# A change to a kernel

A Trainium2 kernel in raw Bass. Each change is traced through the code before it is run; then its result is given, and at the end why.

## The inputs

From the reference program:

~~~python
kernel_name = 'mk_prb_d2_jaxref_r8_39d868'
~~~

The reference program's inputs, by name, type and shape:

~~~text
L0_attn_hidden_states: float32 [4, 1024, 128]
L0_attn_mu0: float32 [128]
L0_attn_W_x0: float32 [160, 128]
L0_attn_W_x2: float32 [128, 160]
L0_attn_x_bias: float32 [5, 128]
L0_attn_W_r: float32 [64, 128]
L0_attn_W_w1: float32 [64, 128]
L0_attn_W_w2: float32 [64, 64]
L0_attn_b_w2: float32 [64]
L0_attn_W_k: float32 [64, 128]
L0_attn_W_v: float32 [128, 128]
L0_attn_W_g: float32 [128, 128]
L0_attn_bonus: float32 [4, 16]
L0_attn_gn_weight: float32 [128]
L0_attn_gn_bias: float32 [128]
L0_attn_W_o: float32 [128, 128]
L0_ffn_Wm: float32 [128, 128]
L0_ffn_bm: float32 [128]
L0_ffn_expert_emb: float32 [16, 16]
L0_ffn_W1: float32 [16, 16, 64]
L0_ffn_b1: float32 [16, 64]
L0_ffn_W2: float32 [16, 64, 16]
L0_ffn_b2: float32 [16, 16]
L0_ffn_Wo: float32 [128, 128]
L0_ffn_bo: float32 [128]
L1_attn_Wc_down: float32 [128, 64]
L1_attn_Wq_up: float32 [64, 128]
L1_attn_Wkv_up: float32 [64, 16]
L1_attn_Wc_proj: float32 [128, 128]
L1_ffn_norm_w: float32 [128]
L1_ffn_router_w: float32 [128, 8]
L1_ffn_w1: float32 [8, 128, 256]
L1_ffn_w3: float32 [8, 128, 256]
L1_ffn_w2: float32 [8, 256, 128]
~~~

## The kernel

This version passes the check below. Parts that the changes do not touch are left out, as marked.

~~~python
from contextlib import ExitStack
import concourse.bass as bass
from concourse import mybir
F32 = mybir.dt.float32
BF16 = mybir.dt.bfloat16
U32 = mybir.dt.uint32
ALU = mybir.AluOpType
ACT = mybir.ActivationFunctionType
AX = mybir.AxisListType.X
P = 128
NB, T, HID = 4, 1024, 128
N = NB * T
TILE = 512
NT = N // TILE
PITCH = TILE + 1
CH = 128
# ... lines 17 to 24 left out
class Kit:
# ... lines 26 to 30 left out
    def sb(self, name, shape, dt=F32, ctx=None):
        return (ctx or self.ctx).enter_context(self.nc.sbuf_tensor(name, shape, dt))
    def ps(self, name, shape=(P, TILE), ctx=None, dt=F32):
        return (ctx or self.ctx).enter_context(self.nc.psum_tensor(name, list(shape), dt))
    def sem(self, name):
        return self.ctx.enter_context(self.nc.semaphore(name))
# ... lines 37 to 67 left out
class Normalise:
# ... lines 69 to 73 left out
    def stage(self, name, c, src, dst, gather, eps, centre=None, last=None, gain=None):
# ... lines 75 to 80 left out
        s.wide = [k.ps(f"{name}_wide{g}", ctx=c) for g in range(4)]
# ... lines 82 to 85 left out
        s.src, s.dst, s.gather, s.eps, s.centre, s.last, s.gain = src, dst, gather, eps, centre, last, gain
        return s
    def tensor(self, s):
        E, e = self.k.nc.tensor, self.k.pe
# ... lines 90 to 119 left out
    def vector(self, s):
        V, v = self.k.nc.vector, self.k.dve
        for i in range(NT // 4):
# ... lines 123 to 129 left out
            for g in range(4):
# ... lines 131 to 133 left out
                if s.gain is None:
                    V.tensor_tensor(s.dst(t), what, s.wide[g][:, :], ALU.mult).then_inc(self.scaled, 1)
                else:
                    V.scalar_tensor_tensor(s.dst(t), what, s.gain, s.wide[g][:, :], ALU.mult, ALU.mult).then_inc(self.scaled, 1)
# ... lines 138 to 157 left out
class Moe0Prepare:
# ... lines 159 to 164 left out
        sb = lambda name, width=TILE, dt=F32: k.sb(f"mp_{name}", [P, width], dt, ctx=c)
# ... lines 166 to 168 left out
    def tensor(self):
        E, e, w, up = self.k.nc.tensor, self.k.pe, self.w, self.up
        for i, t in enumerate(ORDER):
# ... lines 172 to 186 left out
            for m in range(NC):
                p = E.transpose(up[n][:, 0, m * CH:(m + 1) * CH], self.one[:, m * CH:(m + 1) * CH], w("ident"))
# ... lines 189 to 226 left out
    def vector(self):
        V, v, step, up = self.k.nc.vector, self.k.dve, self.step, self.up
        by_group = lambda t: t[:, :].rearrange("p (g e) -> p g e", e=FE)
        wide = lambda t: t[:, :].unsqueeze(2).broadcast_to([P, TILE // FE, FE])
        logits, one, rest, eq = by_group(self.logits), by_group(self.one), by_group(self.rest), by_group(self.eq)
        order = self.w("descending", 0, FE).unsqueeze(1).broadcast_to([P, TILE // FE, FE])
        for i in range(NT):
# ... lines 234 to 236 left out
            V.tensor_reduce(self.peak[:, :], logits, AX, ALU.max).then_inc(step, 1)
# ... lines 238 to 245 left out
            V.tensor_reduce(self.place[:, :], eq, AX, ALU.max).then_inc(step, 1)
# ... lines 247 to 254 left out
            V.scalar_tensor_tensor(rest, one, -3e38, logits, ALU.mult, ALU.add).then_inc(step, 1)
# ... lines 256 to 259 left out
            V.tensor_reduce(self.peak2[:, :], rest, AX, ALU.max).then_inc(step, 1)
# ... lines 261 to 268 left out
            V.tensor_reduce(self.place[:, :], eq, AX, ALU.max).then_inc(step, 1)
# ... lines 270 to 280 left out
            V.tensor_reduce(self.sum[:, :], logits, AX, ALU.add).then_inc(step, 1)
# ... lines 282 to 288 left out
        S, s, up = self.k.nc.sync, self.k.sp, self.up
# ... lines 290 to 337 left out
        sb = lambda name, shape, dt=F32: k.sb(f"m0_{name}", shape, dt, ctx=c)
# ... lines 339 to 347 left out
        S, s, slots = self.k.nc.sync, self.k.sp, self.TERM_SLOTS
# ... lines 349 to 355 left out
        S, s, slots = self.k.nc.sync, self.k.sp, self.SHARE_SLOTS
# ... lines 357 to 366 left out
        E, e, slots = self.k.nc.tensor, self.k.pe, self.TERM_SLOTS
# ... lines 368 to 385 left out
        E, e = self.k.nc.tensor, self.k.pe
# ... lines 387 to 394 left out
        E, e = self.k.nc.tensor, self.k.pe
# ... lines 396 to 414 left out
        V, v, slots = self.k.nc.vector, self.k.dve, self.SHARE_SLOTS
# ... lines 416 to 452 left out
KD, NH, DK, DV = 64, 4, 16, 32
# ... lines 454 to 491 left out
class Recurrence:
# ... lines 493 to 501 left out
        sb = lambda name, *shape: k.sb(f"rw_{name}", [P, *shape], ctx=c)
# ... lines 503 to 519 left out
        self.add, self.state = sb("add", NC, CH), sb("state", NC, CH)
# ... lines 521 to 530 left out
    def bank(self, use, it):
        return self.banks[self.n(use, it) % 2]
# ... lines 533 to 538 left out
    def empties(self, use, it):
        return self.read[self.n(use, it) % 2], 1
# ... lines 541 to 550 left out
    def carrier(self, bank):
        ident = self.k.bf["ident"]
        self.k.nc.tensor.matmul(bank[:, 0:1], ident, ident[:, 0:1], start=True, stop=True)
    def tensor_mus(self, it, i):
        E, e = self.k.nc.tensor, self.k.pe
# ... lines 556 to 560 left out
        E, e = self.k.nc.tensor, self.k.pe
# ... lines 562 to 571 left out
    def tensor(self):
        E, e, w = self.k.nc.tensor, self.k.pe, self.w
        e.wait_ge(self.zeroed, 4)
        for it in range(NT // 2):
# ... lines 576 to 660 left out
            for n in range(NC):
                p = E.transpose(b[:, n * CH:(n + 1) * CH], self.gs[:, n * CH:(n + 1) * CH], w("ident"))
# ... lines 663 to 673 left out
            for s in range(2):
# ... lines 675 to 681 left out
                for n in range(NC):
# ... lines 683 to 685 left out
                    for h in range(NH):
                        p = E.matmul(b[DV * h:DV * h + DV, cols], self.val[s][:, n * CH + DV * h:n * CH + DV * h + DV],
                                     self.full[:, NC * s + n, h, :], start=False, stop=True, skip_group_check=True)
                p.then_inc(self.filled, 1)
    def tensor_project(self, it, i, weight, use):
        E, e = self.k.nc.tensor, self.k.pe
# ... lines 692 to 698 left out
    def scalar(self):
        A, a, w = self.k.nc.scalar, self.k.act, self.w
        a.wait_ge(self.zeroed, 4)
        for it in range(NT // 2):
            for s in range(2):
                yield self.at(it, f"low{s}", SCALAR_LAG)
                for x in range(2):
                    a.wait_ge(*self.full_(f"low{s}{x}", it))
                    A.activation(self.low[s][x][:, :], self.bank(f"low{s}{x}", it)[:, :], ACT.Tanh).then_inc(*self.empties(f"low{s}{x}", it))
            yield self.at(it, "hid", SCALAR_LAG)
            for s in range(2):
# ... lines 710 to 712 left out
                A.activation(self.hidden[s][:, :], self.bank(f"hid{s}", it)[:, :], ACT.Tanh).then_inc(*self.empties(f"hid{s}", it))
# ... lines 714 to 716 left out
            A.activation(self.key[:, :], self.bank("key", it)[:, :], ACT.Copy).then_inc(*self.empties("key", it))
# ... lines 718 to 721 left out
            A.activation(self.rate[:, :], self.bank("rate", it)[:, :], ACT.Exp, bias=w("bw2")).then_inc(*self.empties("rate", it))
# ... lines 723 to 726 left out
            A.activation(self.rec[:, :], self.bank("rec", it)[:, :], ACT.Copy).then_inc(*self.empties("rec", it))
            yield self.at(it, "val", SCALAR_LAG)
            for s in range(2):
                a.wait_ge(*self.full_(f"val{s}", it))
                A.activation(self.val[s][:, :], self.bank(f"val{s}", it)[:, :], ACT.Copy).then_inc(*self.empties(f"val{s}", it))
# ... lines 732 to 735 left out
            for h in LEVELS:
                if h == 64:
                    yield self.at(it, "place64", SCALAR_LAG)
                    for s in range(2):
# ... lines 740 to 744 left out
                        p.then_inc(*self.empties(f"lev32_{s}", it))
                    yield self.at(it, "lev64", SCALAR_LAG)
                    for s in range(2):
                        yield self.at(it, "lev64", SCALAR_LAG) + s * 0.8 * 16 / sum(WIDTHS) * 0.8
                        for half in range(2):
                            use = f"lev64_{s}{half}"
                            a.wait_ge(*self.full_(use, it))
                            A.activation(self.full[0:64, NC * s + 2 * half:NC * s + 2 * half + 2, :, 64:128].rearrange("p c h t -> p (c h) t"),
                                         self.bank(use, it)[0:64, :].rearrange("p (n t) -> p n t", t=64), ACT.Copy).then_inc(*self.empties(use, it))
# ... lines 754 to 761 left out
            A.activation(self.kct[:, :], self.bank("kct", it)[:, :], ACT.Copy).then_inc(*self.empties("kct", it))
            for s in range(2):
# ... lines 764 to 767 left out
                A.activation(self.y[s][:, :], self.bank(f"out{s}", it)[:, :], ACT.Copy).then_inc(*self.empties(f"out{s}", it))
    def vector_mixtures(self, it, i):
        V, v = self.k.nc.vector, self.k.dve
        yield self.at(it, f"mus{i}", VECTOR_LAG)
        for s in range(2):
# ... lines 773 to 777 left out
            V.scalar_tensor_tensor(self.mix[q % 3][:, :], self.bank(f"mus{i}_{s}", it)[:, :], self.w("xbias", i, i + 1), self.delta[s][:, :],
                                   ALU.add, ALU.mult).then_inc(*self.empties(f"mus{i}_{s}", it))
# ... lines 780 to 785 left out
        V, v = self.k.nc.vector, self.k.dve
# ... lines 787 to 806 left out
    def vector_place(self, it, h):
        V, v = self.k.nc.vector, self.k.dve
        for s in range(2):
            b = self.bank(f"lev{h}_{s}", it)
            mask = self.w(f"mask{h}").bitcast(U32).unsqueeze(1).broadcast_to([P, NC * NH, 16])
# ... lines 812 to 814 left out
            V.copy_predicated(o, mask.rearrange("p c (n t) -> p c n t", t=h),
                              b[:, 0:NC * NH * 16].rearrange("p (c n t) -> p c n t", n=16 // h, t=h)).then_inc(*self.empties(f"lev{h}_{s}", it))
    def vector(self):
        V, v, w = self.k.nc.vector, self.k.dve, self.w
# ... lines 819 to 823 left out
        for it in range(NT // 2):
# ... lines 825 to 841 left out
            for s in range(2):
                yield self.at(it, "gated", VECTOR_LAG)
                v.wait_ge(self.tanh_made, 2 * it + s + 1)
                V.scalar_tensor_tensor(self.gate[s][:, :], self.hidden[s][:, :], 1.0, self.bank(f"gate{s}", it)[:, :],
                                       ALU.add, ALU.mult).then_inc(*self.empties(f"gate{s}", it))
# ... lines 847 to 858 left out
            for s in range(2):
                v.wait_ge(*self.full_(f"self{s}", it))
                v.wait_ge(self.fill_a, 2 * it)
                V.tensor_tensor(self.diag[:, s, :, :, :].rearrange("p c h t -> p (c h) t"),
                                self.bank(f"self{s}", it)[:, :].rearrange("p (n t) -> p n t", t=SB),
                                w("eye32").unsqueeze(1).broadcast_to([P, NC * NH, SB]), ALU.mult).then_inc(*self.empties(f"self{s}", it))
            for li, h in enumerate(LEVELS):
# ... lines 866 to 876 left out
                if h <= 16:
                    rv = R[:, :].rearrange("p (j h n t) -> p j h n t", h=NH, n=16 // h, t=h)
                    dst = [rv[:, :, x, :, :] for x in range(NH)]
                    ro = rodd.rearrange("p (j n) h -> p j n h", n=16 // h)
                    gg = self.halves(self.pre, h)[1].rearrange("p (j n) h -> p j n h", n=16 // h)
                else:
                    rv = R[:, :].rearrange("p (j h t) -> p j h t", h=NH, t=h)
                    dst = [rv[:, :, x, :] for x in range(NH)]
                    ro, gg = rodd, self.halves(self.pre, h)[1]
                for x in range(NH):
                    if x == 2:
                        yield self.at(it, f"scale{h}b", VECTOR_LAG)
                    if h == 1:
                        p = V.tensor_scalar(dst[x], ro, w("headmask", x, x + 1), None, ALU.mult)
                    else:
                        p = V.scalar_tensor_tensor(dst[x], gg, w("headmask", x, x + 1), ro, ALU.mult, ALU.mult)
# ... lines 893 to 912 left out
            V.tensor_tensor(self.add[:, :, :], self.bank("add", it)[:, :].rearrange("p (c d) -> p c d", d=CH),
                            w("statemask").unsqueeze(1).broadcast_to([P, NC, CH]), ALU.mult).then_inc(*self.empties("add", it))
# ... lines 915 to 918 left out
            for n in range(NC):
                v.wait_ge(self.state_made, 5 * it + n + 1)
                dst = self.state[:, n + 1, :] if n + 1 < NC else self.carry[:, :]
                V.scalar_tensor_tensor(dst, self.state[:, n, :], self.total[CH][:, n:n + 1], self.add[:, n, :], ALU.mult, ALU.add).then_inc(self.state_made, 1)
    def tensor_out(self):
        E, e, w = self.k.nc.tensor, self.k.pe, self.w
# ... lines 925 to 949 left out
    def scalar_out(self):
        A, a, w = self.k.nc.scalar, self.k.act, self.w
        for it in range(1, NT // 2 + 1):
# ... lines 953 to 958 left out
            A.activation(self.kct[0:64, :], self.bank("gv", it)[0:64, :], ACT.Sqrt, bias=self.eps[0:64]).then_inc(*self.empties("gv", it))
# ... lines 960 to 963 left out
    def vector_out(self, moe0):
        V, v = self.k.nc.vector, self.k.dve
        for it in range(1, NT // 2 + 1):
            yield self.slot(it, GN["centre"])
            for s in range(2):
                v.wait_ge(*self.full_(f"gm{s}", it))
                V.tensor_tensor(self.y[s][:, :], self.y[s][:, :], self.bank(f"gm{s}", it)[:, :], ALU.subtract).then_inc(*self.empties(f"gm{s}", it))
# ... lines 971 to 974 left out
            for s in range(2):
                v.wait_ge(*self.full_(f"gs{s}", it))
                v.wait_ge(*self.done(f"gm{s}", it))
                V.tensor_tensor(self.y[s][:, :], self.y[s][:, :], self.bank(f"gs{s}", it)[:, :], ALU.mult).then_inc(*self.empties(f"gs{s}", it))
# ... lines 979 to 983 left out
            for s in range(2):
# ... lines 985 to 990 left out
                V.tensor_tensor(xc, self.bank(f"go{s}", it)[:, :], xc, ALU.add).then_inc(*self.empties(f"go{s}", it))
class Shared:
# ... lines 993 to 998 left out
    def bank(self, *key):
        return self.banks[self.number[key] % len(self.banks)]
# ... lines 1001 to 1008 left out
    def empties(self, *key):
        return self.taken[self.number[key] % len(self.banks)], 1
# ... lines 1011 to 1013 left out
AH, AD = 16, 8
HG = 4
NG = AH // HG
QB = T // CH
MROW = TERMS * AD
VW = 32
SCALE = AD ** -0.5
TASKS = NB * NG
class Layer1Start:
    def __init__(self, k, c, w, x, xt, zt, eps, qstack, kstack, vstack):
# ... lines 1024 to 1035 left out
        sb = lambda name, *shape, dt=F32: [k.sb(f"ap_{name}{n}", [P, *shape], dt, ctx=c) for n in range(2)]
# ... lines 1037 to 1040 left out
        self.values = sb("values", NC, VW)
    STEPS = 9
    def tensor(self):
        E, e, w = self.k.nc.tensor, self.k.pe, self.w
        for c in range(NT + 2):
            if c < NT:
                e.wait_ge(self.x_made, c - 1)
                for m in range(NC):
                    p = E.transpose(self.bank_x[c % 2][:, m * CH:(m + 1) * CH], self.x[:, c * TILE + m * CH:c * TILE + (m + 1) * CH], w("ident"))
# ... lines 1050 to 1052 left out
            if 0 < c <= NT:
# ... lines 1054 to 1056 left out
                for m in range(NC):
                    p = E.transpose(self.bank_n[d % 2][:, m * CH:(m + 1) * CH], self.zt[:, d * NC + m, :], w("ident"))
                p.then_inc(self.n_filled, 1)
    def tensor_project(self, c):
        E, e, w, latent = self.k.nc.tensor, self.k.pe, self.w, self.latent[c % 2]
# ... lines 1062 to 1070 left out
        for m in range(NC):
            p = E.matmul(self.bank_v[:, m * VW:(m + 1) * VW], latent[:, m * CH:(m + 1) * CH], w("wvup"), start=True, stop=True)
# ... lines 1073 to 1098 left out
    def vector(self):
        V, v, step, split = self.k.nc.vector, self.k.dve, self.step, self.split
        for c in range(NT + 2):
# ... lines 1102 to 1118 left out
            if c > 1:
# ... lines 1120 to 1136 left out
                V.tensor_tensor(self.values[d % 2][:, :, :], self.bank_v[:, 0:NC * VW].rearrange("p (n v) -> p n v", v=VW),
                                self.w("sumcolumn").unsqueeze(1).broadcast_to([P, NC, VW]), ALU.add).then_inc(self.values_made, 1)
    def sync(self):
        S, s = self.k.nc.sync, self.k.sp
        for c in range(NT):
# ... lines 1142 to 1144 left out
            for m in range(TERMS):
                S.dma_start(self.qstack[b, :, m * AD:(m + 1) * AD, cols], self.q_parts[ACT_PARTS[m]][half][:, :]).then_inc(self.q_sent[half], 16)
            s.wait_ge(self.split, 8 * c + 8)
            for m in range(TERMS):
                S.dma_start(self.kstack[b, m * AD:(m + 1) * AD, cols], self.k_parts[WEIGHT_PARTS[m]][half][0:AD, :]).then_inc(self.k_sent[half], 16)
            s.wait_ge(self.values_made, c + 1)
            S.dma_start(self.vstack[b, :, half * NC * VW:(half + 1) * NC * VW], self.values[half][:, :, :].rearrange("p n v -> p (n v)")).then_inc(self.v_sent[half], 16)
# ... lines 1152 to 1171 left out
MAX_USES = [(blk, a, seg) for blk in range(QB) for a in range(2) for seg in range(1 + blk // 4)]
AHEAD = 5
SUM_STEPS = [(th, blk) for th in range(2) for blk in range(4 * (th + 1))]
# ... lines 1175 to 1217 left out
        after = [uses[order[n - 1]]] if n else []
# ... lines 1219 to 1232 left out
class AttentionLoads:
    Q_SLOTS = 4
    def __init__(self, k, c, qstack, kstack, vstack):
        self.k, self.qstack, self.kstack, self.vstack = k, qstack, kstack, vstack
        self.qs, self.ks = k.sb("al_qs", [P, self.Q_SLOTS, 2, T], BF16, ctx=c), k.sb("al_ks", [P, 2, T], BF16, ctx=c)
        self.vs = k.sb("al_vs", [P, 2, QB, VW], ctx=c)
        self.maxima = k.nc.dram_tensor("maxima", (TASKS, 3, HG, T), BF16, kind="Internal").ap()
# ... lines 1240 to 1243 left out
        V = self.k.nc.vector
# ... lines 1245 to 1252 left out
    def sync(self, asum, wide):
        S, s = self.k.nc.sync, self.k.sp
        s.wait_ge(self.zeroed, 2)
        last = 2 * len(SUM_STEPS) - 1
        for i in range(TASKS):
# ... lines 1258 to 1264 left out
            for half in range(2):
                src = self.qstack[b, g * HG:(g + 1) * HG].rearrange("(a h) r t -> h r a t", h=2)[half]
# ... lines 1267 to 1271 left out
    def sync_maxima(self, amax):
        S, s = self.k.nc.sync, self.k.sp
        for i in range(TASKS):
            yield amax.turn_place(i) + 9.0
            s.wait_ge(amax.sent[i % 2], 48 * (i // 2 + 1))
            for half in range(2):
                src = self.maxima[i].rearrange("m (a h) t -> h m a t", h=2)[half]
                S.dma_start(self.qs[64 * half + MROW:64 * half + MROW + 3, i % self.Q_SLOTS, :, :], src).then_inc(self.m_landed[i % self.Q_SLOTS], 16)
class AttentionMax:
    def __init__(self, k, c, w, loads, wide):
        self.k, self.w, self.loads = k, w, loads
        sb = lambda name, *shape, dt=F32: k.sb(f"am_{name}", [P, *shape], dt, ctx=c)
        self.wide = wide
        self.top, self.rest, self.rows = [sb(f"top{n}", HG, QB) for n in range(2)], sb("restm", CH), sb("rows", CH)
        self.later = sb("later", HG, QB // 2)
        self.parts = [[sb(f"part{n}{m}", CH, dt=BF16) for m in range(3)] for n in range(2)]
        self.split, self.sent, self.joined = k.sem("am_split"), [k.sem(f"am_sent{n}") for n in range(2)], k.sem("am_joined")
    def turn_place(self, i):
        return self.wide.place["turn", i]
    def sync(self):
        S, s = self.k.nc.sync, self.k.sp
        for i in range(TASKS):
            yield self.turn_place(i) + 4.0
            s.wait_ge(self.split, 4 * i + 4)
            for m in range(3):
                dst = self.loads.maxima[i, m].rearrange("a (q t) -> (a q) t", t=CH)
                S.dma_start(dst, self.parts[i % 2][m][0:HG * QB, :]).then_inc(self.sent[i % 2], 16)
    def keys_queries(self, i, blk, a, half, seg, n):
# ... lines 1300 to 1307 stand in the diff
                    yield self.turn_place(i - 1)
                    self.tensor_turn(i - 1)
                yield wide.place["max", i, m]
                self.loads.q_here(self.k.pe, i)
                self.loads.k_here(self.k.pe, i // NG)
                n = min((blk + 1) * CH - seg * TILE, TILE)
# ... lines 1314 to 1322 stand in the diff
    def tensor_turn(self, i):
        E, e, wide = self.k.nc.tensor, self.k.pe, self.wide
        e.wait_ge(*wide.free("turn", i))
        e.wait_ge(self.joined, i + 1)
        E.transpose(wide.bank("turn", i)[0:HG * QB, 0, 0:CH], self.top[i % 2][:, :, :].rearrange("p h q -> p (h q)"), self.w("ident")).then_inc(wide.filled, 1)
    def vector(self):
        V, v, wide = self.k.nc.vector, self.k.dve, self.wide
        for i in range(TASKS):
            top = self.top[i % 2]
            for m, (blk, a, seg) in enumerate(MAX_USES):
                if i and m == AHEAD:
                    yield self.turn_place(i - 1) + 0.3
                    yield from self.vector_turn(i - 1)
                yield wide.place["max", i, m] + 0.3
                n = min((blk + 1) * CH - seg * TILE, TILE)
                if i > 1:
                    v.wait_ge(*wide.full("turn", i - 2))
                if i and seg:
# ... lines 1341 to 1347 stand in the diff
            V.tensor_tensor(top[:, :, 4:QB], top[:, :, 4:QB], self.later[:, :, :], ALU.min).then_inc(self.joined, 1)
        yield self.turn_place(TASKS - 1) + 0.3
        yield from self.vector_turn(TASKS - 1)
    def vector_turn(self, i):
        V, v, wide = self.k.nc.vector, self.k.dve, self.wide
        nr = HG * QB
        v.wait_ge(*wide.full("turn", i))
        v.wait_ge(self.split, 4 * i)
        V.tensor_copy(self.rows[0:nr, :], wide.bank("turn", i)[0:nr, 0, 0:CH]).then_inc(*wide.empties("turn", i))
        yield self.turn_place(i) + 0.35
        hi, mid, lo = (q[0:nr, :] for q in self.parts[i % 2])
# ... lines 1359 to 1367 left out
class AttentionSum:
    def __init__(self, k, c, w, loads, amax, wide, shared):
        self.k, self.w, self.loads, self.amax, self.shared = k, w, loads, amax, shared
        sb = lambda name, *shape, dt=F32: k.sb(f"ax_{name}", [P, *shape], dt, ctx=c)
        self.wide = wide
        self.sums = k.ps("ax_sums", ctx=c)
        self.prob, self.y = sb("prob", 3, HG, TILE), sb("y", 2, NG, T)
        self.weighed, self.y_made = k.sem("ax_weighed"), k.sem("ax_y_made")
    def weigh(self, i, m):
        E, e = self.k.nc.tensor, self.k.pe
        th, blk = SUM_STEPS[m]
        g = len(SUM_STEPS) * i + m
        b = i // NG
        off = max(0, blk * CH - th * TILE)
        if blk == 0:
# ... lines 1383 to 1386 left out
        for h in range(HG):
            p = E.matmul(self.sums[VW * h:VW * h + VW, off:TILE], self.loads.vs[:, b % 2, blk, :], self.prob[:, g % 3, h, off:TILE],
                         start=blk == 0, stop=True, skip_group_check=True)
        p.then_inc(self.weighed, 1)
    def tensor(self):
        E, e, wide = self.k.nc.tensor, self.k.pe, self.wide
        for i in range(TASKS):
            b = i // NG
            for m, (th, blk) in enumerate(SUM_STEPS):
                off = max(0, blk * CH - th * TILE)
                for a in range(2):
# ... lines 1398 to 1403 left out
                    for x in range(2):
                        rows = slice(64 * x, 64 * x + MROW + 3)
                        p = E.matmul(wide.bank("sum", i, u)[:, x, off:TILE], self.loads.ks[rows, b % 2, blk * CH:(blk + 1) * CH],
                                     self.loads.qs[rows, i % self.loads.Q_SLOTS, a, th * TILE + off:(th + 1) * TILE], start=True, stop=True)
                    if blk >= 4 * th:
                        for x in range(2):
                            p = E.matmul(wide.bank("sum", i, u)[:, x, off:off + CH], self.k.bf["ident"], self.k.bf["earlier_t"], start=False, stop=True, skip_group_check=True)
# ... lines 1411 to 1416 left out
    def scalar(self):
        A, a_, wide = self.k.nc.scalar, self.k.act, self.wide
        for i in range(TASKS):
            for m, (th, blk) in enumerate(SUM_STEPS):
                off = max(0, blk * CH - th * TILE)
                g = len(SUM_STEPS) * i + m
                for a in range(2):
# ... lines 1424 to 1428 left out
                    A.activation(self.prob[:, g % 3, 2 * a:2 * a + 2, off:TILE], wide.bank("sum", i, u)[:, :, off:TILE], ACT.Exp, scale=SCALE).then_inc(*wide.empties("sum", i, u))
    def vector(self):
        V, v = self.k.nc.vector, self.k.dve
# ... lines 1432 to 1440 left out
class AttentionOut:
    def __init__(self, k, c, w, asum, xt, shared):
        self.k, self.w, self.asum, self.xt, self.shared = k, w, asum, xt, shared
        self.inverse = k.sb("ao_inverse", [P, NC, AH], ctx=c)
        self.scaled = k.sb("ao_scaled", [P, NC, AH, AD], ctx=c)
        self.turned = k.sb("ao_turned", [P, NC, CH], ctx=c)
        self.inverted = k.sem("ao_inverted")
    def tensor(self):
        E, e, shared = self.k.nc.tensor, self.k.pe, self.shared
        for c in range(NT):
            b, half = divmod(c, 2)
            for n in range(NC):
# ... lines 1453 to 1455 left out
                for g in range(NG):
                    first = half * TILE + n * CH
                    p = E.transpose(shared.bank("out_t", c, n)[:, g * CH:(g + 1) * CH], self.asum.y[:, b % 2, g, first:first + CH], self.w("ident"))
# ... lines 1459 to 1461 left out
            for n in range(NC):
                e.wait_ge(*shared.done("out_t", c, n))
                p = E.transpose(shared.bank("out_n", c)[:, n * CH:(n + 1) * CH], self.scaled[:, n, :, :].rearrange("p a d -> p (a d)"), self.w("ident"))
# ... lines 1465 to 1471 left out
    def vector(self):
        V, v, shared = self.k.nc.vector, self.k.dve, self.shared
        for c in range(NT):
            for n in range(NC):
                yield shared.place["out_t", c, n] + 0.8
                sums = shared.bank("out_t", c, n)[:, :].rearrange("p (a v) -> p a v", v=VW)
# ... lines 1478 to 1481 left out
                V.reciprocal(self.inverse[:, n, :].unsqueeze(2), sums[:, :, AD:AD + 1]).then_inc(self.inverted, 1)
                v.wait_ge(self.inverted, NC * c + n + 1)
                V.tensor_tensor(self.scaled[:, n, :, :], sums[:, :, 0:AD], self.inverse[:, n, :].unsqueeze(2).broadcast_to([P, AH, AD]),
                                ALU.mult).then_inc(*shared.empties("out_t", c, n))
# ... lines 1486 to 1488 left out
            V.tensor_tensor(xc, shared.bank("out_p", c)[:, :], xc, ALU.add).then_inc(*shared.empties("out_p", c))
    def scalar(self):
        A, a, shared = self.k.nc.scalar, self.k.act, self.shared
        for c in range(NT):
# ... lines 1493 to 1496 left out
            A.activation(self.turned[:, :, :].rearrange("p n d -> p (n d)"), shared.bank("out_n", c)[:, :], ACT.Copy).then_inc(*shared.empties("out_n", c))
ROUTE_STEPS = 33
class Route:
    def __init__(self, k, c, w, zt, spare, eps, shared):
        self.k, self.w, self.zt, self.eps, self.shared = k, w, zt, eps, shared
        sb = lambda name, *shape, dt=F32: k.sb(f"mr_{name}", [P, *shape], dt, ctx=c)
# ... lines 1503 to 1507 left out
        self.peak, self.peak2, self.which, self.sum = (sb(name, GT) for name in ("peak", "peak2", "which", "sum"))
        self.chosen, self.ranks, self.count = sb("chosen", ME, GT), sb("ranks", ME * GT + 1), sb("count", ME)
        self.full_blocks, self.nblocks = sb("full_blocks", ME, GT * CH // BLOCK), sb("nblocks", ME)
        self.before, self.first, self.base, self.base2 = sb("before", ME, ME), sb("first", ME), sb("base", ME), sb("base2", ME)
# ... lines 1512 to 1519 left out
    def scalar(self, combined):
        A, a, shared = self.k.nc.scalar, self.k.act, self.shared
        for ph, (loop, g) in enumerate(PHASES):
# ... lines 1523 to 1533 left out
            for c in range(GC):
# ... lines 1535 to 1538 left out
                A.activation(self.turned[:, c * NC:(c + 1) * NC, :].rearrange("p n t -> p (n t)"), shared.bank("turned", ph, c)[:, :],
                             ACT.Copy).then_inc(*shared.empties("turned", ph, c))
# ... lines 1541 to 1543 left out
            A.activation(self.logits[:, :, :].rearrange("p n e -> p (n e)"), shared.bank("logits", ph)[:, 0:GT * ME], ACT.Copy).then_inc(*shared.empties("logits", ph))
# ... lines 1545 to 1550 left out
    def tensor(self):
        E, e, shared = self.k.nc.tensor, self.k.pe, self.shared
        for ph, (loop, g) in enumerate(PHASES):
            for c in range(GC):
# ... lines 1555 to 1557 left out
                for m in range(NC):
                    p = E.transpose(shared.bank("turned", ph, c)[:, m * CH:(m + 1) * CH], self.zn[g][:, c * NC + m, :], self.w("ident"))
# ... lines 1560 to 1573 left out
        V, v = self.k.nc.vector, self.k.dve
        V.memset(self.ranks[:, 0:1], 0.0).then_inc(self.cleared, 1)
        v.wait_ge(self.cleared, 1)
    def vector(self, combined, scattered):
        V, v, w, step, shared = self.k.nc.vector, self.k.dve, self.w, self.step, self.shared
        wide = lambda t: t[:, :].unsqueeze(2).broadcast_to([P, GT, ME])
        order = w("descending", 0, ME).unsqueeze(1).broadcast_to([P, GT, ME])
        for ph, (loop, g) in enumerate(PHASES):
            tile0, n, at = self.tile_first(ph), ROUTE_STEPS * ph, ROUTE[ph]
            for c in range(GC):
                yield at + 1.2 * c + 0.9
                v.wait_ge(self.squared, GC * ph + c + 1)
                V.tensor_reduce(self.ss[:, c * NC:(c + 1) * NC], self.sq[c % 2][:, :, :], AX, ALU.add).then_inc(self.ss_made, 1)
# ... lines 1587 to 1602 left out
            V.tensor_reduce(self.peak[:, :], self.logits[:, :, :], AX, ALU.max).then_inc(step, 1)
# ... lines 1604 to 1611 left out
            V.tensor_reduce(self.which[:, :], self.eq[:, :, :], AX, ALU.max).then_inc(step, 1)
# ... lines 1613 to 1617 left out
            V.scalar_tensor_tensor(self.rest[:, :, :], self.one[:, :, :], -3e38, self.logits[:, :, :], ALU.mult, ALU.add).then_inc(step, 1)
# ... lines 1619 to 1621 left out
            V.tensor_reduce(self.peak2[:, :], self.rest[:, :, :], AX, ALU.max).then_inc(step, 1)
# ... lines 1623 to 1631 left out
            V.tensor_reduce(self.which[:, :], self.eq[:, :, :], AX, ALU.max).then_inc(step, 1)
# ... lines 1633 to 1649 left out
            V.tensor_reduce(self.sum[:, :], self.soft[:, :, :], AX, ALU.add).then_inc(step, 1)
# ... lines 1651 to 1671 left out
            V.tensor_reduce(self.nblocks[:, :], self.full_blocks[:, :, :], AX, ALU.add).then_inc(step, 1)
# ... lines 1673 to 1678 left out
            V.tensor_reduce(self.first[:, :], self.before[:, :, :], AX, ALU.add).then_inc(step, 1)
            yield at + 30.1
            v.wait_ge(step, n + 26)
            V.scalar_tensor_tensor(self.base[:, :], self.first[:, :], float(BLOCK), shared.bank("prefix", ph)[:, 0:ME], ALU.mult, ALU.add).then_inc(*shared.empties("prefix", ph))
# ... lines 1683 to 1701 left out
            V.tensor_reduce(self.peak[:, :], self.one[:, :, :], AX, ALU.add)
            V.tensor_reduce(self.which[:, :], self.two[:, :, :], AX, ALU.add)
            V.tensor_reduce(self.past[:, :], self.is_past[:, :, :], AX, ALU.add).then_inc(step, 1)
# ... lines 1705 to 1709 left out
class Experts:
    def __init__(self, k, c, w, route, zt, xt, spare, shared, weights, out):
        self.k, self.w, self.route, self.zt, self.xt, self.shared = k, w, route, zt, xt, shared
        self.weights, self.out = weights, out
        self.tokens = [k.nc.dram_tensor(f"slot_tokens{g}", (NBLK * BLOCK, HID), F32, kind="Internal").ap() for g in range(GROUPS)]
        self.results = [k.nc.dram_tensor(f"slot_results{ph}", (NBLK * BLOCK, HID), F32, kind="Internal").ap() for ph in range(len(PHASES))]
        sb = lambda name, *shape: k.sb(f"m1_{name}", [P, *shape], ctx=c)
# ... lines 1717 to 1729 left out
    def blank(self, zeros):
        for tokens in self.tokens:
            dst = tokens.rearrange("(s p) d -> p s d", p=P)
            self.k.nc.sync.dma_start(dst, zeros.unsqueeze(1).broadcast_to([P, NBLK * BLOCK // P, HID])).then_inc(self.blanked, 16)
    def gpsimd_scatter(self):
        G, g_ = self.k.nc.gpsimd, self.k.pool
        for ph, (loop, g) in enumerate(PHASES):
            for i in range(GT):
                for n in range(2):
# ... lines 1739 to 1742 left out
                    G.indirect_dma_start(self.tokens[g], bass.IndirectOffsetOnAxis(ap=self.route.slots[g][n][:, i:i + 1], axis=0),
                                         self.route.zn[g][:, i, :], None).then_inc(self.scattered[ph], 16)
    def gpsimd_gather(self):
        G, g_ = self.k.nc.gpsimd, self.k.pool
        for ph, (loop, g) in enumerate(PHASES):
            for c in range(GC):
                q = GC * ph + c
                for n in range(2):
                    for m in range(NC):
# ... lines 1752 to 1755 left out
                        G.indirect_dma_start(self.back[q % 2][:, n, m, :], None, self.results[ph],
                                             bass.IndirectOffsetOnAxis(ap=self.route.slots[g][n][:, c * NC + m:c * NC + m + 1], axis=0)).then_inc(self.gathered[q % 2], 16)
    def sync_weights(self):
        S, s = self.k.nc.sync, self.k.sp
# ... lines 1760 to 1771 left out
        S, s = self.k.nc.sync, self.k.sp
# ... lines 1773 to 1781 left out
        S, s = self.k.nc.sync, self.k.sp
# ... lines 1783 to 1789 left out
        S, s = self.k.nc.sync, self.k.sp
# ... lines 1791 to 1795 left out
        E, e, shared = self.k.nc.tensor, self.k.pe, self.shared
# ... lines 1797 to 1826 left out
    def tensor_turn(self, ph, b):
        E, e, shared = self.k.nc.tensor, self.k.pe, self.shared
# ... lines 1829 to 1831 left out
        for s in range(2):
            p = E.transpose(shared.bank("t", ph, b)[:, s * CH:(s + 1) * CH], self.rows[n % 3][:, s, :], self.w("ident"))
        p.then_inc(shared.filled, 1)
    def tensor_down(self, ph, b):
        E, e, shared = self.k.nc.tensor, self.k.pe, self.shared
# ... lines 1837 to 1858 left out
    def scalar_turned(self):
        A, shared = self.k.nc.scalar, self.shared
        for ph in range(len(PHASES)):
            for b in range(NBLK):
# ... lines 1863 to 1865 left out
                A.activation(self.tok[n % 2][:, :], shared.bank("t", ph, b)[:, 0:BLOCK], ACT.Copy).then_inc(*shared.empties("t", ph, b))
# ... lines 1867 to 1876 left out
    def scalar_results(self):
        A, shared = self.k.nc.scalar, self.shared
        for ph in range(len(PHASES)):
            for b in range(NBLK):
# ... lines 1881 to 1883 left out
                A.activation(self.y[n % 2][:, :, :].rearrange("p s d -> p (s d)"), shared.bank("y", ph, b)[:, 0:2 * HID], ACT.Copy).then_inc(*shared.empties("y", ph, b))
    def vector(self):
        V, v, shared = self.k.nc.vector, self.k.dve, self.shared
        for ph in range(len(PHASES)):
            for b in range(NBLK):
# ... lines 1889 to 1891 left out
                V.scalar_tensor_tensor(self.act_h[n % 2][:, :], self.act_h[n % 2][:, :], 1.0, shared.bank("a", ph, b)[:, :],
                                       ALU.add, ALU.mult).then_inc(*shared.empties("a", ph, b))
# ... lines 1894 to 1898 left out
                V.tensor_tensor(self.hid[n % 2][:, :], self.act_h[n % 2][:, :], shared.bank("b", ph, b)[:, :], ALU.mult).then_inc(*shared.empties("b", ph, b))
    def vector_combine(self):
        V, v = self.k.nc.vector, self.k.dve
# ... lines 1902 to 1921 left out
        V, v = self.k.nc.vector, self.k.dve
# ... lines 1923 to 1928 left out
def program(nc, dram):
    with ExitStack() as ctx:
        k = Kit(nc, ctx, dram)
        consts = {}
        def w(name, a=0, b=None):
            array, off, width = COLS[name]
            return consts[array][:, off + a:off + (width if b is None else b)]
# ... lines 1936 to 1938 left out
        qstack, kstack = scratch("qstack", (NB, AH, TERMS * AD, T), BF16), scratch("kstack", (NB, TERMS * AD, T), BF16)
        vstack = scratch("vstack", (NB, P, QB * VW))
# ... lines 1941 to 1943 left out
        k.bf = {}
        bf = {"ident": k.sb("bf_ident", [P, P], BF16)}
        k.bf["ident"] = bf["ident"][:, :]
# ... lines 1947 to 1949 left out
        with ExitStack() as c0:
            consts["const0"] = k.sb("const0", list(dram["const0"].shape), ctx=c0)
            xn = k.sb("xn", [P, NT * PITCH + 1], ctx=c0)
            w1s = k.sb("w1s", [TERMS * FD, FE * FI], BF16, ctx=c0)
            with ExitStack() as c1:
                zeros = k.sb("zeros", [P, HID], ctx=c1)
                weights = Moe0Weights(k, c1, w, w1s)
                last = lambda V, t: V.tensor_scalar(xn[:, (t + 1) * PITCH:(t + 1) * PITCH + 1], xn[:, t * PITCH + TILE:t * PITCH + TILE + 1],
                                                    w("follows", t, t + 1), None, ALU.mult)
                ln0 = norm.stage("ln0", c1, tile(x), tile(xn, PITCH, 1), w("mean128", 0, 32), eps[:, 0:1], w("mean128"), last=last)
            with ExitStack() as c1:
                up = Ring(k, "m0_up", [k.ps(f"m0_up{n}", (P, 2, TILE), ctx=c1) for n in range(2)])
                prep = Moe0Prepare(k, c1, w, xn, stack, shares, up)
                rw = Recurrence(k, c1, w, xn, x, eps[:, 0:1])
# ... lines 1964 to 1970 stand in the diff
        with ExitStack() as c1:
            start = Layer1Start(k, c1, w, x, xt, zt, eps[:, 0:1], qstack, kstack, vstack)
        with ExitStack() as c1:
            shared = Shared(k, "sh", [k.ps(f"sh_bank{n}", ctx=c1) for n in range(SHARED_BANKS)], PLACE)
            wide = Shared(k, "wide", [k.ps(f"wide{n}", (P, 2, TILE), ctx=c1) for n in range(2)], wide_uses())
            loads = AttentionLoads(k, c1, qstack, kstack, vstack)
            amax = AttentionMax(k, c1, w, loads, wide)
            asum = AttentionSum(k, c1, w, loads, amax, wide, shared)
            aout = AttentionOut(k, c1, w, asum, xt, shared)
            route = Route(k, c1, w, zt, x[:, 4 * TILE:8 * TILE], eps[:, 1:2], shared)
            experts = Experts(k, c1, w, route, zt, xt, x[:, 0:4 * TILE], shared, dram["experts"], dram["out"])
        ln0.means = 0
        def sync_program():
# ... lines 1984 to 1988 left out
            experts.blank(zeros[:, :])
# ... lines 1990 to 2024 left out
        def vector_program():
            q = k.dve
            nc.vector.memset(eps[:, 0:1], 1e-5).then_inc(ready, 1)
            nc.vector.memset(zeros[:, :], 0.0).then_inc(ready, 1)
            nc.vector.memset(eps[:, 1:2], 1e-6).then_inc(ready, 1)
            nc.vector.memset(xn[:, 0:1], 0.0).then_inc(ready, 1)
            q.wait_ge(loaded["x"], 16)
            q.wait_ge(loaded["shared"], 16)
            q.wait_ge(loaded["const0"], 16)
            nc.vector.tensor_copy(bf["ident"][:, :], w("ident")).then_inc(ready, 1)
            norm.vector(ln0)
            k.meet(q, 1)
# ... lines 2037 to 2043 stand in the diff
            loads.start()
            route.start()
            merge(route.vector(experts.combined, experts.scattered), experts.vector(), experts.vector_combine(), aout.vector(),
                  amax.vector(), asum.vector(), experts.vector_total(), ordered=True)
        def gpsimd_program():
            q = k.pool
            q.wait_ge(loaded["const0"], 16)
            weights.gpsimd()
            k.meet(q, 1)
            merge(prep.gpsimd(), moe0.gpsimd(), ordered=True)
# ... lines 2054 to 2062 left out
def pack(array, parts):
    import numpy as np
    off, out = 0, []
    for name, a in parts:
        a = np.asarray(a)
        if a.shape[0] < P:
            a = np.concatenate([a, np.zeros((P - a.shape[0], a.shape[1]), a.dtype)])
# ... lines 2070 to 2072 left out
    return np.ascontiguousarray(np.concatenate(out, axis=1))
def arrays(**inputs):
    import numpy as np
    g = {n: np.asarray(a) for n, a in inputs.items()}
    a = {n[8:]: v for n, v in g.items() if n.startswith("L0_attn_")}
    f32 = np.float32
    col = lambda v: v.reshape(-1, 1)
    pad = lambda m, cols: np.concatenate([m, np.zeros((m.shape[0], cols - m.shape[1]), m.dtype)], axis=1)
    part = np.arange(P)
    x0t = a["W_x0"].T
    x2 = a["W_x2"].reshape(HID, 5, 32)
    shared = [("mean128", np.full((P, P), 1 / P, f32)),
             ("spread", np.concatenate([(part[:, None] == 32 * g + 8 * (part // 32)).astype(f32) for g in range(4)], axis=1)),
             ("ident", np.eye(P, dtype=f32)),
             ("descending", np.tile(np.arange(16, 0, -1).astype(f32), (P, 1)))]
    parts = [
             ("mean32", np.kron(np.eye(4, dtype=f32), np.full((32, 32), 1 / 32, f32))),
             ("follows", np.tile(np.array([1, 0], f32), (P, NT // 2))),
             ("carries", np.tile(np.array([0, 1], f32), (P, NT // 4))),
             ("headmask", ((part[:, None] % KD) // DK == np.arange(NH)).astype(f32)),
             ("statemask", ((part[:, None] % KD) // DK == part // DV).astype(f32)),
             ("eye32", (part[:, None] % SB == np.arange(SB)).astype(f32))]
    s32 = part[:, None] % SB
    for h in LOW:
        right = np.array([t for t in range(SB) if (t // h) % 2])
        parts.append((f"mask{h}", ((s32 // (2 * h) == right // (2 * h)) & ((s32 // h) % 2 == 0)).astype(f32)))
    parts += [("mu0", col(a["mu0"])), ("wx00", x0t[:, :P]), ("wx01", pad(x0t[:, P:], P)), ("xbias", a["x_bias"].T)]
    for i in range(5):
        m = np.zeros((P, P), f32)
        m[32 * (i % 4):32 * (i % 4) + 32] = x2[:, i, :].T
        parts.append((f"wx2{i}", m))
    parts += [("wr", a["W_r"].T), ("wk", a["W_k"].T), ("ww1", pad(a["W_w1"].T, P)), ("ww2", a["W_w2"].T),
              ("bw2", np.tile(col(a["b_w2"]), (2, 1))), ("bonus", np.tile(col(a["bonus"].reshape(-1)), (2, 1))),
              ("wv", a["W_v"].T), ("wg", a["W_g"].T), ("wo", a["W_o"].T), ("gnw", col(a["gn_weight"])), ("gnb", col(a["gn_bias"]))]
    g0 = {n[7:]: v for n, v in g.items() if n.startswith("L0_ffn_")}
    emb = np.zeros((P, P), f32)
    for n in range(FH):
        emb[n * FD:(n + 1) * FD, n * FE:(n + 1) * FE] = g0["expert_emb"]
    parts += [("wm", g0["Wm"]), ("bm", col(g0["bm"])), ("emb", emb),
              ("wo0", np.tile(g0["Wo"].reshape(FH, 1, FD, HID), (1, P // FD, 1, 1)).reshape(FH, P, HID).transpose(1, 0, 2).reshape(P, -1)),
              ("b1", g0["b1"].reshape(EP, P).T), ("b2", g0["b2"].reshape(2, P).T), ("bo", col(g0["bo"]))]
    for n in range(3):
        parts.append((f"rows{n}", col(np.repeat(np.array([p == n for p in WEIGHT_PARTS], f32), FD))))
    w2 = np.zeros((EP, 2, FI, 2, FD), f32)
    for n in range(2):
        w2[:, n, :, n, :] = g0["W2"].reshape(EP, 2, FI, FD)[:, n]
    parts.append(("w2", np.transpose(w2.reshape(EP, P, 2 * FD), (1, 0, 2)).reshape(P, EP * 2 * FD)))
    w1 = np.ascontiguousarray(np.tile(np.transpose(g0["W1"], (1, 0, 2)).reshape(FD, FE * FI), (TERMS, 1)))
    a1 = {n[8:]: v for n, v in g.items() if n.startswith("L1_attn_")}
    f1 = {n[7:]: v for n, v in g.items() if n.startswith("L1_ffn_")}
# ... lines 2123 to 2129 stand in the diff
             ("blockstart", np.tile((BLOCK * np.arange(GT * CH // BLOCK)).astype(f32), (P, 1))),
             ("lower", np.tile((np.arange(ME)[None, :] < np.arange(ME)[:, None]).astype(f32).reshape(1, -1), (P, 1))),
             ("blocks", np.tile(np.arange(NBLK).astype(f32), (P, 1)))]
    w2 = f1["w2"].reshape(ME, 2, P, HID).transpose(0, 2, 1, 3).reshape(ME, P, 2 * HID)
    experts = np.ascontiguousarray(np.concatenate([f1["w1"], f1["w3"], w2], axis=2))
    return {"experts": experts, "w1": w1, "x": np.ascontiguousarray(a["hidden_states"].reshape(N, HID).T), "shared": pack("shared", shared), "const0": const0, "const1": pack("const1", parts)}
def make(bacc, ins):
    nc = bacc("TRN2", target_bir_lowering=False, num_devices=1)
    dram = {n: nc.dram_tensor(f"in_{n}", v.shape, mybir.dt.from_np(v.dtype), kind="ExternalInput").ap() for n, v in ins.items()}
    dram["out"] = nc.dram_tensor("out_0", (N, HID), F32, kind="ExternalOutput").ap()
    program(nc, dram)
    return nc
def kernel(**inputs):
    import concourse.bacc as bacc
    import numpy as np
# ... lines 2145 to 2148 left out
    return np.ascontiguousarray(r.results[0]["out_0"]).reshape(NB, T, HID)
~~~

## The check

Each version is built for the chip and then run in the instruction-level simulator with its race detector on. The run must end, and the outputs must be finite and agree with the reference within bounds. A version can fail by a data race, a semaphore race, a deadlock, NaN or inf, wrong values, a read of memory that it has not written, or a refusal by the build. The simulator fills memory that was never written with NaN and refuses most reads of bytes that still belong to an earlier tile. The race detector takes semaphore waits and drains, with what follows from them, as order. Queue order serves between TensorE's matmuls and transposes, except in the row-tile case below; on another engine it does not order a compute instruction's write after an earlier compute instruction's read, whatever the distance. It also counts as data races, when nothing orders them, two engines on one PSUM bank and 32-partition quadrant, reads included; two matmuls from different row tiles of one tiling mode into one bank and quadrant; and two Pool instructions in which different Q7 cores both read or both write the same 16 partitions, the cores being counted from each operand's start partition. A wait on an engine's compute instruction covers its earlier compute instructions. Most reads of SBUF or PSUM bytes last written under another tensor's name are refused, padding included.

## Change 1, to the kernel above

~~~diff
--- before.py
+++ after.py
@@ -1300,8 +1300,7 @@
         rows = slice(64 * half, 64 * half + MROW)
         return self.loads.qs[rows, i % self.loads.Q_SLOTS, a, blk * CH:(blk + 1) * CH], self.loads.ks[rows, (i // NG) % 2, seg * TILE:seg * TILE + n]
     def tensor(self):
-        E, e, wide, mask = self.k.nc.tensor, self.k.pe, self.wide, self.k.bf["later_s"]
-        ident = self.k.bf["ident"]
+        E, e, wide = self.k.nc.tensor, self.k.pe, self.wide
         for i in range(TASKS):
             for m, (blk, a, seg) in enumerate(MAX_USES):
                 if i and m == AHEAD:
@@ -1314,9 +1313,6 @@
                 e.wait_ge(*wide.free("max", i, m))
                 for x in range(2):
                     p = E.matmul(wide.bank("max", i, m)[:, x, 0:n], *self.keys_queries(i, blk, a, x, seg, n), start=True, stop=True)
-                if seg == blk // 4:
-                    for x in range(2):
-                        p = E.matmul(wide.bank("max", i, m)[:, x, n - CH:n], ident, mask, start=False, stop=True, skip_group_check=True)
                 p.then_inc(wide.filled, 1)
         yield self.turn_place(TASKS - 1)
         self.tensor_turn(TASKS - 1)
@@ -1341,7 +1337,14 @@
                     v.wait_ge(self.joined, i)
                 v.wait_ge(*wide.full("max", i, m))
                 dst = self.later[:, 2 * a:2 * a + 2, blk - 4] if seg else top[:, 2 * a:2 * a + 2, blk]
-                V.tensor_reduce(dst, wide.bank("max", i, m)[:, :, 0:n], AX, ALU.max, negate=True).then_inc(*wide.empties("max", i, m))
+                if seg == blk // 4:
+                    for x in range(2):
+                        h = 2 * a + x
+                        p = V.tensor_tensor_reduce(wide.bank("max", i, m)[:, x, 0:n], wide.bank("max", i, m)[:, x, 0:n], self.w("later_s", TILE - n, TILE), -1.0, 3e38, ALU.add, ALU.min,
+                                                   accum_out=self.later[:, h, blk - 4:blk - 3] if seg else top[:, h, blk:blk + 1])
+                    p.then_inc(*wide.empties("max", i, m))
+                else:
+                    V.tensor_reduce(dst, wide.bank("max", i, m)[:, :, 0:n], AX, ALU.max, negate=True).then_inc(*wide.empties("max", i, m))
             yield wide.place["max", i, len(MAX_USES) - 1] + 0.31
             v.wait_ge(*wide.done("max", i, len(MAX_USES) - 1))
             v.wait_ge(*wide.done("max", i, len(MAX_USES) - 2))
@@ -1964,7 +1967,7 @@
                 moe0 = Moe0(k, c1, w, w1s, stack, shares, x, up, prep)
                 moe0.rw = rw
         consts["const1"] = k.sb("const1", list(dram["const1"].shape))
-        for name in ("later_s", "earlier_t"):
+        for name in ("earlier_t",):
             bf[name] = k.sb(f"bf_{name}", [P, P], BF16)
             k.bf[name] = bf[name][:, :]
         xt, zt = k.sb("xt", [P, N // CH, HID]), k.sb("zt", [P, N // CH, HID])
@@ -2037,7 +2040,7 @@
             merge(prep.vector(), moe0.vector(), rw.vector(), rw.vector_out(moe0), ordered=True)
             k.meet(q, 2)
             q.wait_ge(loaded["const1"], 16)
-            for name in ("later_s", "earlier_t"):
+            for name in ("earlier_t",):
                 nc.vector.tensor_copy(bf[name][:, :], w(name)).then_inc(ready, 1)
             start.vector()
             k.meet(q, 3)
@@ -2123,7 +2126,7 @@
     later = np.where(part[None, :] > part[:, None], f32(-1e30), f32(0))
     const0 = pack("const0", parts)
     parts = [("wdown", pad(a1["Wc_down"], P)), ("wqup", a1["Wq_up"]), ("wkup", pad(a1["Wkv_up"][:, :AD], 32)),
-              ("wvup", pad(a1["Wkv_up"][:, AD:], VW)), ("later_s", later), ("earlier_t", later.T),
+              ("wvup", pad(a1["Wkv_up"][:, AD:], VW)), ("later_s", np.concatenate([np.zeros((P, TILE - CH), f32), later], axis=1)), ("earlier_t", later.T),
               ("sumcolumn", np.tile((np.arange(VW) == AD).astype(f32), (P, 1))),
               ("normw", np.tile(f1["norm_w"].reshape(1, HID), (P, 1))), ("router", f1["router_w"]), ("wproj", a1["Wc_proj"]),
              ("earlier", (part[:, None] < part[None, :]).astype(f32)), ("ones", np.ones((P, P), f32)),
~~~

### Trace

1. The diff, hunk by hunk.
 - `AttentionMax.tensor`: the `mask` and `ident` locals go, and with them the two bf16 identity matmuls that added the mask into `bank[:, x, n - CH:n]`.
 - `AttentionMax.vector`: for `seg == blk // 4`, one `tensor_reduce` becomes two `tensor_tensor_reduce`. Each covers one head, in place in PSUM, with its result in `top` or `later`. One increment follows the second.
 - `program`: the SBUF tensor `bf_later_s` (256 bytes per partition) goes.
 - `vector_program`: one `tensor_copy` with its `ready` increment goes.
 - `arrays`: `later_s` grows from 128 to 512 columns of const1 (384 zero columns, then `later`).

2. PE side. For each use PE waits `wide.free("max", i, m)` and issues two matmuls with `start=True`, one per 2 KiB half of the pair. `p.then_inc(wide.filled, 1)` now sits on the x=1 score matmul. The count per use remains one. No wait stood inside the removed block, so none is lost. The removed matmuls were also the only printed users of `bf["later_s"]`; `earlier_t` keeps its allocation and its copy.

3. Does the increment cover both halves? Matmuls complete in program order on TensorE, and a wait on an instruction covers the earlier ones. The x=0 bank is therefore complete when `filled` rises.

4. Mask geometry. `n = min((blk + 1) * CH - seg * TILE, TILE)`.
 - blk 0, seg 0: n=128, and the slice is columns 384:512 of `later_s`, all of it `later`.
 - blk 2, seg 0: n=384, slice 128:512, which is 256 zeros then `later`.
 - blk 3: n=512, slice 0:512.
 - blk 4, seg 1: n=128, slice 384:512 again. blk 7, seg 1: n=512, the full row.
 In each case the last 128 columns carry the mask, as `n - CH:n` did.
 Orientation: the stationary operand is the query block, so partitions are queries and columns are keys. The identity product gave `mask[p, j]`, and `later` is -1e30 where j > p. Direct addition gives the same matrix.

5. Which uses take the new branch? For blk 0 to 3 only seg 0 exists, and 0 == blk // 4, so all take it and write `top[:, h, blk:blk + 1]`. For blk 4 to 7, seg 0 keeps the reduce over 512 unmasked keys into `top`, and seg 1 writes `later[:, h, blk - 4:blk - 3]`. `later` has four columns (QB // 2), so blk 7 gives 3:4, within bounds. h = 2a + x runs over 0..3.

6. Arithmetic. With add first, scale -1.0 and a running min from 3e38, the result is min over keys of -(score + mask), which equals -max(score + mask), the old `negate=True` output. Masked entries become +1e30 and lose the min; the diagonal key is always unmasked, so the result is finite. Adding fp32 zero leaves scores unchanged. The later `ALU.min` of `top` and `later` still combines negated maxima. The Trainium skill does not say what argument order this builder method takes; a scale, an initial value and two ops fit the call, but the printed lines offer no second use to compare.

7. Operand legality. in0 is fp32 PSUM and in1 is fp32 SBUF, so there is one PSUM tensor input; the Trainium skill's page on PSUM allows at most one. The output is PSUM fp32, a 4-byte dtype, aligned. Each call stays in one half of the pair. All start at partition 0, and the second SBUF input is absent, so the quadrant hang condition does not arise. In-place use reads and writes each element at the same place.

8. Who else touches the PSUM bytes now being written by DVE? Question: can a DVE write race an earlier read by ACT of a "sum" use on the same pair? PE waits on `wide.free(...)` before writing the pair, and DVE waits `wide.full("max", i, m)` after PE, so the ACT read is ordered through PE. An earlier DVE read of that bank is ordered along the same path. The next PE write waits on the `taken` increment attached to the x=1 call, which covers the x=0 call. VectorE writes leave `has_written` alone, and every next use begins with `start=True`. Closed.

9. `top` and `later` hazards. Task i=2 writes `top[0]`, last read by the transpose of turn 0; `v.wait_ge(*wide.full("turn", i - 2))` precedes. Task i=1, seg 1 writes `later`, read by the join of task 0; `v.wait_ge(self.joined, i)` precedes. Before the join, the waits on `done` for the last two uses cover their increments, and thus the earlier DVE calls, both calls per use. In the last task, i=15, the same lines hold. The two calls of a use write different columns, so no overlap appears between neighbours.

10. Who writes the mask bytes? const1 is loaded by DMA, and DVE executes `q.wait_ge(loaded["const1"], 16)` before `start.vector()`, well before `amax.vector()`. The tensor lives in the program scope. `w` takes offset and width from `COLS`; the code filling `COLS` is in omitted lines, but `const1` takes its shape from the array. Other names are looked up through the same table.

11. `ready` total. Before: eps, zeros, eps, xn, ident give 5, then two copies give 7. Now the total is 6. Does anything wait for 7? The waits on `ready` are in omitted lines. `k.meet(q, 3)` stands between the copy and attention, but its body is omitted also. No printed line demands 7; this remains the largest unseen item.

12. Space. const1 grows by 384 × 4 = 1536 bytes and `bf_later_s` frees 256, for a net 1280 bytes per partition. const1 is allocated after the `c0` scope, so only the later phases bear it. The total cannot be formed from the printed lines.

13. Weighing. No printed line gives a race, wrong value or missing initialisation. The riskiest new access is the in-place DVE write into the `wide` pair, closed by `p.then_inc(*wide.empties("max", i, m))` and PE's `wide.free`. The remaining doubts are a hidden wait for `ready` at 7 (a deadlock) and the builder's view of the new call. The forecast is a pass.

Verdict before the run: it passes the check (chance of passing: 73 in 100).

### Result

The version passed the check. It also gave the right result on a Trainium2 chip.

## Why change 1 passed

A near version failed with a data race:

~~~text
RaceCondition: Single-core race (core 0)
WRITE(am_spent) without proper synchronization with prior op WRITE(am_spent) which is DVE instruction #988, but this WRITE is only synchronized with DVE instructions through #987.
[cut]
~~~

From that version to this one:

~~~diff
--- before.py
+++ after.py
@@ -1284,5 +1284,5 @@
         self.wide = wide
         self.top, self.rest, self.rows = [sb(f"top{n}", HG, QB) for n in range(2)], sb("restm", CH), sb("rows", CH)
-        self.later, self.spent = sb("later", HG, QB // 2), sb("spent", TILE)
+        self.later = sb("later", HG, QB // 2)
         self.parts = [[sb(f"part{n}{m}", CH, dt=BF16) for m in range(3)] for n in range(2)]
         self.split, self.sent, self.joined = k.sem("am_split"), [k.sem(f"am_sent{n}") for n in range(2)], k.sem("am_joined")
@@ -1341,5 +1341,5 @@
                     for x in range(2):
                         h = 2 * a + x
-                        p = V.tensor_tensor_reduce(self.spent[:, 0:n], wide.bank("max", i, m)[:, x, 0:n], self.w("later_s", TILE - n, TILE), -1.0, 3e38, ALU.add, ALU.min,
+                        p = V.tensor_tensor_reduce(wide.bank("max", i, m)[:, x, 0:n], wide.bank("max", i, m)[:, x, 0:n], self.w("later_s", TILE - n, TILE), -1.0, 3e38, ALU.add, ALU.min,
                                                    accum_out=self.later[:, h, blk - 4:blk - 3] if seg else top[:, h, blk:blk + 1])
                     p.then_inc(*wide.empties("max", i, m))
~~~

`tensor_tensor_reduce` must write a full elementwise result as well as `accum_out`, and nothing reads that result. It is the easiest place to break, because such calls follow each other on DVE with no wait between them.

Here the result goes back in place to `wide.bank("max", i, m)[:, x, 0:n]`. The x=0 and x=1 calls of a use write different 2 KiB halves. The next use of the same pair is ordered through PE: `p.then_inc(*wide.empties("max", i, m))`, then `e.wait_ge(*wide.free("max", i, m))`, new matmuls, and `v.wait_ge(*wide.full("max", i, m))`. The `accum_out` columns differ by head and block, and the `full("turn", i - 2)` and `joined` waits guard their reuse.

The near version sent every result to one scratch, `self.spent[:, 0:n]`. The message reports a WRITE(am_spent) after DVE instruction #988 that is synchronized only through #987. Likely the pair is the x=0 and x=1 calls of one use; the message does not print the second call. The deciding rule behind that message: two writes to the same bytes by different DVE instructions need a wait or an explicit drain between them, even when nobody reads them. The Vector skill page says its DRAIN does not make a same-engine read-after-write safe; for two writes it gives no such measurement. The near version's effect on a chip: not run.

The trace in hindsight. The forecast was right. Step 8 decided it, with step 7's remark that each call stays in one half: reuse of a pair passes through PE, and the increment on the x=1 call covers x=0. Step 9 did the same for the `accum_out` columns. Step 6 took the argument order of the new call as a guess, and the right values settle it. Step 10 leaned on the omitted code that fills `COLS`, and step 11 on omitted waits for `ready`; the completed run settles that no wait needs a seventh increment and that the widened mask is found. Step 12 left the space total open, and the build settles it.

To carry over. When a reduction is replaced by an instruction that also writes an unused elementwise result, check what orders each of those writes after the previous write to the same bytes. A single scratch shared by back-to-back DVE calls has no such order, while an in-place write to a bank already handed over by semaphores inherits one.
